# A change to a kernel

A Trainium2 kernel in Tile. Each change is traced through the code before it is run; then its result is given, and at the end why.

## The inputs

The reference program's inputs, by name, type and shape:

~~~text
x: float32 [8192, 32]
src: int32 [262144]
dst: int32 [262144]
edge_attr_32: float32 [262144, 32]
edge_attr_4: float32 [262144, 4]
edge_type_64: int32 [262144]
edge_weight: float32 [262144]
L0_gnn_weight: float32 [64, 32, 32]
L3_gnn_W1: float32 [32, 64]
L3_gnn_b1: float32 [64]
L3_gnn_W2: float32 [64, 256]
L3_gnn_b2: float32 [256]
L3_gnn_si_w0: float32 [8, 8]
L3_gnn_si_w1: float32 [8, 8]
~~~

## The kernel

This version passes the check below. Parts that the changes do not touch are left out, as marked.

~~~python
from contextlib import ExitStack
import numpy as np
import concourse.bacc as bacc
import concourse.bass as bass
import concourse.tile as tile
from concourse import mybir
from concourse._compat import with_exitstack
from concourse.bass_utils import run_bass_kernel_spmd
from concourse.masks import make_identity
FP = mybir.dt.float32
BF = mybir.dt.bfloat16
I32 = mybir.dt.int32
AF = mybir.ActivationFunctionType
OP = mybir.AluOpType
AX = mybir.AxisListType
PSUM = bass.MemoryType.PSUM
DRAM = bass.MemoryType.DRAM
P = 128
N = 8192
E = 262144
D = 32
R = 64
NB = N // P
EPS = 1e-5
ALPHA = 0.25
C110 = 1.0 / np.sqrt(3.0)
SI = 1.0 / np.sqrt(8.0)
TT = E // P
GT = 8
GG = TT // GT
WS = N // GG
WT = 32
LC = 8
NC = E // P
TG = 4
GE = TG * P
NPAD = NB * GE
NSLOT = E + NPAD
NG = NSLOT // GE
SG = 8
NSG = NG // SG
ST = SG * TG
NT = NSLOT // P
W = 40
BC = 16
CH = 64
CC = 512
NCC = P * D // CC
def ready(c):
    return min(GG, 4 * (LC * (c + 1) - 1) + 5)
def made_by(g):
    return min(CB, max(0, (g - 8 + 1) * CB // SP1))
RATE = lambda g: 1.5
# ... lines 54 to 86 left out
class Flow:
    def __init__(self, tc, engine, name):
        self.e, self.n, self.seen = engine, 0, {}
        self.sem = tc.alloc_semaphore(f"{name}_done")
    def after(self, *marks):
        for sem, n in filter(None, marks):
            if self.seen.get(id(sem), 0) < n:
                self.e.wait_ge(sem, n)
                self.seen[id(sem)] = n
        return self.e
    def mark(self, ins):
        ins.then_inc(self.sem, 1)
        self.n += 1
        self.seen_self = self.n
        return (self.sem, self.n)
class Landing:
    def __init__(self, tc, name):
        self.sem, self.n = tc.alloc_semaphore(name), 0
    def add(self, ins):
        ins.then_inc(self.sem, 16)
        self.n += 16
        return (self.sem, self.n)
    def mark(self):
        return (self.sem, self.n)
MS = 64
RG = 4
NU = N // 8
CB = 256
WB = 4
AW = 41200
NQ1 = 8
NC1 = 32
SP1 = GG - 8 - 4
U8 = mybir.dt.uint8
@with_exitstack
def in_order(ctx: ExitStack, tc, x, a, w0, w1, b1, w2, si, keep):
    nc = tc.nc
    dram = ctx.enter_context(tc.tile_pool(name="fdram", bufs=1, space=DRAM))
    const = ctx.enter_context(tc.tile_pool(name="fconst", bufs=1))
    pool = ctx.enter_context(tc.tile_pool(name="fps", bufs=1, space=PSUM))
    m = {}
    m["ytab"] = dram.tile([N * R, D], FP, name="fytab")
    m["xtab"] = dram.tile([N, D], FP, name="fxtab")
    m["hist"] = dram.tile([GG + 4, 8, 16], FP, name="fhist")
    for k in range(2):
        m[f"amat{k}"] = dram.tile([NC1 // 2, NQ1, P * 2048 + 2304], FP, name=f"famat{k}")
    m["cmat"] = dram.tile([CB, P, 2048], U8, name="fcmat")
    def sb(name, shape, dt=FP):
        m[name] = const.tile(shape, dt, name="f_" + name)
# ... lines 136 to 140 left out
    sb("iota_s", [P, P])
    sb("iota_b", [P, 16], BF)
    sb("pair", [P, P, 2], BF)
    sb("stack", [P, D])
    sb("upper", [P, P])
    sb("small", [P, 8])
    sb("lnf", [P, 3, LC * D])
    sb("lns", [P, 4, LC])
    sb("arena", [P, AW])
    m["bank"] = pool.tile([P, 8, 512], FP, name="bank")
    res = keep.tile([P, NB, D], FP, name="x_a")
    m["x_a"] = res
    bad = keep.tile([1, 1], I32, name="bad")
    with tc.tile_critical():
        raw_layers(tc, x, a, w0, w1, b1, w2, si, m, bad)
    return res, bad
def raw_layers(tc, x, a, w0, w1, b1, w2, si, m, bad):
    nc = tc.nc
    PE, V, A, G, S = (Flow(tc, e, n) for e, n in ((nc.tensor, "pe"), (nc.vector, "dve"), (nc.scalar, "act"),
                                                  (nc.gpsimd, "pool"), (nc.sync, "sp")))
    bank, arena = m["bank"], m["arena"]
    x_a, x_b, src, row, rel = (m[k] for k in ("x_a", "x_b", "src", "row", "rel"))
    ident, shift, stack, small = (m[k] for k in ("ident", "shift", "stack", "small"))
# ... lines 164 to 166 left out
    class Carve:
        def __init__(self, at=0):
            self.at = at
        def __call__(self, *shape, dt=FP, parts=P):
            n = int(np.prod(shape))
            words = n // {BF: 2, U8: 4}.get(dt, 1)
            v = arena[:parts, self.at:self.at + words]
            if dt != FP:
                v = v.bitcast(dt)
            self.at += words
            assert self.at <= AW, self.at
            if len(shape) == 2:
                v = v.rearrange("p (a b) -> p a b", b=shape[1])
            elif len(shape) == 3:
                v = v.rearrange("p (a b c) -> p a b c", b=shape[1], c=shape[2])
            elif len(shape) == 4:
                v = v.rearrange("p (a b c d) -> p a b c d", b=shape[1], c=shape[2], d=shape[3])
            return v
    def load(q, sem, dest, source):
        return Landing(tc, sem).add(q.e.dma_start(dest, source))
    def now(f):
        return (f.sem, f.n)
    def own(f, ins):
        mk = f.mark(ins)
        f.after(mk)
        return mk
    cut = Carve()
    meta_l = cut(P, 32, dt=BF)
    meta_k = cut(P, 32, dt=BF)
    meta_w = cut(P, 32)
    oh_l = cut(2, 8, P, 2, dt=BF)
    oh_k = cut(2, 8, 4 * 64, 2, dt=BF).rearrange("p b k (w s) r -> p b k w s r", s=64)
    w_p = cut(3, WB * 16, dt=BF)
    w_r = cut(2, WB * 16)
    st_c = cut(2, 4, 2, 256, dt=U8)
    sums1 = cut(2, 256)
    assert cut.at <= 16384
    slot1 = [arena[:, 16384 + 2048 * k:16384 + 2048 * (k + 1)] for k in range(8)]
    cut = Carve(16384)
    st_a = cut(2, 8, 4 * 64).rearrange("p b z (q h w) -> p b z q h w", q=4, h=2)
    cut = Carve(20992)
    rel_b = cut(TT, dt=BF)
    xr = cut(2, GT * D)
    cut = Carve(16384 + 6 * 2048)
    xg = cut(4, WT, D)
    oh = cut(4, GT // 2, P, 2, dt=BF)
    xp = cut(4, GT, 3, D, dt=BF)
    win = cut(64, D)
    y1 = cut(NB, D)
# ... lines 216 to 222 left out
    cut = Carve()
    oh_lo = cut(16 * GT, 16, 16, dt=BF)
    oh_hi = [cut(8 * GT, 16, 8, dt=BF)]
    dg = cut
    dg4, pre, idx, idx2 = dg(4, 64), dg(2, 64), dg(64, dt=I32), dg(64, dt=I32)
    NY = 5
    ys = cut(NY, 4, 512)
    w0_s = cut(R * D)
    xT = cut(NB // 4, P)
    oh_hi.append(cut(8 * GT, 16, 8, dt=BF))
    mask = cut(16, 16)
    c16 = cut(16, 16)
# ... lines 235 to 237 left out
    digits = x_b.rearrange("p d f -> p (d f)")
    hi_b = digits[:, 0:TT // 2].bitcast(BF)
    lo_b = digits[:, TT // 2:TT].bitcast(BF)
    iota = bank[:, 7, 0:P]
    iota2 = bank[:, 7, 0:P].bitcast(BF).rearrange("p (c r) -> p c r", r=2)
    w_ps = bank[:, 7, P:P + 3 * WB * 8]
    wv_ = w_ps.bitcast(BF).rearrange("p (c n) -> p c n", c=3)
    x_ps = bank[:, 7, 2 * P:2 * P + GT * D]
    dsti = rel.bitcast(I32)
# ... lines 247 to 268 left out
    own(G, G.e.affine_select(out=mask, in_=mask, compare_op=OP.is_ge, fill=0.0, base=0,
                             pattern=[[0, 16], [-8, 16]], channel_multiplier=1))
# ... lines 271 to 288 left out
    def beginnings():
# ... lines 290 to 345 left out
        f = 0
        while k < 64:
            V.e.tensor_copy(pre[:, 1 - f, 0:k], pre[:, f, 0:k])
            own(V, V.e.tensor_add(pre[:, 1 - f, k:], pre[:, f, k:], pre[:, f, 0:64 - k]))
# ... lines 350 to 352 left out
        PE.after(vm, g3, cm)
        pm = PE.mark(PE.e.matmul(bank[:, 6, 0:1], upper, pre[:, f, 63:64], start=True, stop=True))
        V.after(pm)
        own(V, V.e.tensor_copy(small[:, 7:8], bank[:, 6, 0:1]))
        own(V, V.e.tensor_scalar(idx, pre[:, 1 - f, :], small[:, 7:8], None, op0=OP.add))
# ... lines 358 to 363 left out
        for k in range(64):
            if k % 4 == 0 and k:
                for _ in range(2 if k < 48 else 1):
                    yield
                G.after(now(PE))
# ... lines 369 to 372 left out
        V.e.tensor_reduce(ok[:, 0:1], rel, AX.X, OP.max)
        own(V, V.e.tensor_reduce(ok[:, 1:2], rel, AX.X, OP.min))
        own(V, V.e.tensor_scalar(ok[:, 0:1], ok[:, 0:1], float(P - 1), None, op0=OP.is_gt))
        own(V, V.e.tensor_scalar(ok[:, 1:2], ok[:, 1:2], 0.0, ok[:, 0:1], op0=OP.is_lt, op1=OP.max))
# ... lines 377 to 381 left out
        PE.after(om)
        pm = PE.mark(PE.e.matmul(bank[0:1, 6, 8:9], ok[:, 3:4], small[:, 1:2], start=True, stop=True))
        V.after(pm)
        own(V, V.e.tensor_copy(bad, bank[0:1, 6, 8:9]))
    def indirect(dest, table, ix):
        return G.e.indirect_dma_start(out=dest, out_offset=None, in_=table,
                                      in_offset=bass.IndirectOffsetOnAxis(ap=ix, axis=0))
    PE.after(x_in, w_in, g1, g3)
# ... lines 390 to 394 left out
    for j in range(NB // 4):
        for c in range(4):
# ... lines 397 to 400 left out
            for h in range(2):
# ... lines 402 to 404 left out
                for q in (2 * h, 2 * h + 1):
                    ins = PE.e.matmul(bank[:, 2 * b + q % 2, :], xT[q * D:(q + 1) * D, j, :],
                                      w0_s[q * D:(q + 1) * D, c * 512:(c + 1) * 512], start=True, stop=True)
                pm = PE.mark(ins)
                Q = A if busy or h == 0 else V
                Q.after(pm, ld.mark() if ld.n else None)
                o, yp = ys[:, u, 2 * h:2 * h + 2, :], bank[:, 2 * b:2 * b + 2, :]
                freed[b] = Q.mark(Q.e.tensor_copy(o, yp) if Q is V else Q.e.activation(o, yp, AF.Copy))
            S.after(freed[(n - 2) % 3], freed[b])
            ld.add(S.e.dma_start(ytab[j * 4 * P * R:(j + 1) * 4 * P * R, :].rearrange(
# ... lines 415 to 418 left out
    TP = 8
    g_ld = [[Landing(tc, f"gath{k}_{n}") for n in range(WT // TP)] for k in range(4)]
    LAG = 2
# ... lines 422 to 424 left out
    def gathers(table, ix, s, t0=0, n=WT):
# ... lines 426 to 428 left out
        for t in range(t0, t0 + n):
            ld = g_ld[k][t // TP]
            if t % TP == 0:
                G.after(taken[k][t // TP])
                if len(under_way) >= LAG:
                    G.after(under_way[-LAG])
            indirect(xg[:, k, t, :], table[:, :], ix[:, s * WT + t:s * WT + t + 1]).then_inc(ld.sem, 16)
            ld.n += 16
            if t % TP == TP - 1:
                under_way.append(ld.mark())
        return k, under_way[-(WT // TP):]
    lnf, lns = m["lnf"], m["lns"]
    x_st = Landing(tc, "st_x")
    ln_last = [None]
    def normalize(l, c, acc, pm, x_in, x_out, x3=None, more=None):
        ds = slice(c * LC, (c + 1) * LC)
        y, yc, sq = (lnf[:, k].rearrange("p (d f) -> p d f", f=D) for k in range(3))
        V.after(pm, ln_last[0])
        read = own(V, V.e.tensor_add(y, acc.rearrange("p (d f) -> p d f", f=D), x_in[:, ds, :]))
        if more is not None:
            own(V, V.e.tensor_add(y, y, more[:, ds, :]))
        own(V, V.e.tensor_reduce(lns[:, 0], y, AX.X, OP.add))
        own(V, V.e.tensor_scalar(lns[:, 1], lns[:, 0], 1.0 / D, None, op0=OP.mult))
        vm = V.mark(V.e.tensor_sub(yc, y, lns[:, 1, :, None].to_broadcast([P, LC, D])))
        A.after(vm)
        V.after(A.mark(A.e.activation(sq, yc, AF.Square)))
# ... lines 455 to 457 left out
        xo = x_out[:, ds, :]
        ln_last[0] = V.mark(V.e.tensor_tensor(xo, yc, lns[:, 3, :, None].to_broadcast([P, LC, D]), op=OP.mult))
        if x3 is not None:
            r1, r2 = y, sq
            V.after(ln_last[0])
            own(V, V.e.tensor_copy(x3[:, ds, 0:D], xo))
            own(V, V.e.tensor_sub(r1, xo, x3[:, ds, 0:D]))
            own(V, V.e.tensor_copy(x3[:, ds, D:2 * D], r1))
            own(V, V.e.tensor_sub(r2, r1, x3[:, ds, D:2 * D]))
            ln_last[0] = V.mark(V.e.tensor_copy(x3[:, ds, 2 * D:], r2))
        if l == 2:
            S.after(ln_last[0])
            x_st.add(S.e.dma_start(xtab.rearrange("(d p) f -> p d f", p=P)[:, ds, :], xo))
        return read
    def windows(c, acc, free):
        d0 = c * LC
        todo = []
        for j in [0, 1, 2, 3, -2, -1, 4]:
            lo, hi = 0, LC
            while 4 * (d0 + lo) + j < 0:
                lo += 1
            while 4 * (d0 + hi - 1) + j >= GG:
                hi -= 1
            if lo < hi:
                todo.append((j, lo, hi))
        nw = win.shape[1] // 4
        wv = win.rearrange("p (d j) f -> p d j f", j=4)
        PE.after(*free)
        pieces = []
        for j, lo, hi in todo:
            g0 = (4 * (d0 + lo) + j) // 4 % nw
            cutat = lo + min(hi - lo, nw - g0)
            pieces.append((j, lo, cutat, g0))
            if cutat < hi:
                pieces.append((j, cutat, hi, 0))
        for n, (j, lo, hi, g0) in enumerate(pieces):
            ins = PE.e.matmul(acc[:, lo * D:hi * D].rearrange("p (d f) -> p d f", f=D),
                              shift[:, P - WS * j:2 * P - WS * j], wv[:, g0:g0 + hi - lo, j % 4, :],
                              start=(n == 0), stop=(n == len(pieces) - 1))
        return PE.mark(ins)
    def pairs(o, c, v):
        n = v.shape[-1] // 2
        return V.e.tensor_tensor(o, iota2[:, None, 0:c].to_broadcast([P, n, c, 2]),
                                 v.rearrange("p (n r) -> p n r", r=2)[:, :, None, :].to_broadcast([P, n, c, 2]),
                                 op=OP.is_equal)
    def one_hot(o, t, n):
        return V.e.tensor_tensor(o, iota[:, None, :].to_broadcast([P, n, P]),
                                 rel[:, t:t + n, None].to_broadcast([P, n, P]), op=OP.is_equal)
    def slots():
# ... lines 507 to 519 left out
        PE.after(vm)
        free = [None] * 4
        n = 0
        for f, dest in ((0, meta_l), (1, meta_k), (2, meta_w)):
            for k4 in range(8):
                b = n % 4
                n += 1
                PE.after(free[b])
                for k in range(4):
                    kp = 4 * k4 + k
                    ins = PE.e.transpose(bank[:, 3 + b, k * P:(k + 1) * P],
                                         rg[:, 2 * kp:2 * kp + 2, :, f].rearrange("p h s -> p (h s)"), ident)
                pm = PE.mark(ins)
                A.after(pm)
                free[b] = A.mark(A.e.activation(dest[:, :, 4 * k4:4 * k4 + 4].rearrange("p n k -> p k n"),
                                                bank[:, 3 + b, :].rearrange("p (k n) -> p k n", n=P), AF.Copy))
        return now(A)
    oh_used = [None, None]
    pair_free = [None, None]
# ... lines 539 to 541 left out
    def matrices(i):
# ... lines 543 to 565 left out
        for q in range(4):
# ... lines 567 to 570 left out
            for j in range(4):
                for h in range(2):
# ... lines 573 to 578 left out
                    ins = PE.e.matmul(o[:, 1], lo_, hi_[:, 3], start=False, stop=True)
            pm = PE.mark(ins)
            A.after(pm, st_ld[b].mark() if q == 0 and st_ld[b].n else None)
            A.e.activation(st_c[:, b, q], two[:, :, 0:256], AF.Copy)
            pair_free[u] = am = A.mark(A.e.activation(
                st_a[:, b, :, q].rearrange("p z h w -> p h z w"),
                two[:, :, 256:512].rearrange("p h (z w) -> p h z w", w=32), AF.Copy))
        oh_used[b] = pm
        S.after(am)
        st_ld[b].add(S.e.dma_start(amat[i // 128][i // 8 % 16, :, 0:P * 2048].rearrange("z (p w) -> p z w", w=2048)[:, :, 256 * (i % 8):256 * (i % 8 + 1)],
                                   st_a[:, b].rearrange("p z q h w -> p z (q h w)")))
        stored[i] = st_ld[b].add(S.e.dma_start(cmat[i], st_c[:, b].rearrange("p u h c -> p (u h c)")))
    order1 = plan()
    first_of = {}
    for n, (_, c, z, f, l) in enumerate(order1):
        first_of.setdefault(c, n)
    n_in = len(order1)
    got = [max([z + 1 for _, c, z, _, _ in order1 if c == k], default=0) for k in range(NC1)]
    late = [(c, z) for c in range(NC1) for z in range(got[c], NQ1)]
    items = [(c, z) for _, c, z, _, _ in order1] + late
    m_ld = [Landing(tc, f"ld_m{k}") for k in range(8)]
    land1, used1, loaded = {}, {}, [0]
    acc_free = [None]
    sums1_free = [None, None]
    turns = [0]
    turned = []
    added = []
    normed = {}
    def slot_of(n):
        r = n - n_in
        if r < 3:
            return 3 + n % 3, n - 3
        order = [3 + (n_in + k) % 3 for k in range(3)] + [0, 1, 2, 6, 7]
        return order[r % 8], (n - 8 if r >= 8 else None)
    def load1(n, *more):
        c, z = items[n]
        k, before = slot_of(n)
        S.after(stored[8 * c + 6], stored[8 * c + 7], used1.get(before), *more)
        land1[n] = m_ld[k].add(S.e.dma_start(slot1[k], amat[c // 16][c % 16, z, 0:P * 2048].rearrange("(p w) -> p w", w=2048)))
    def pump():
        while loaded[0] < len(items) and loaded[0] < n_in + 3:
            n = loaded[0]
            c, z = items[n]
            if made < 8 * (c + 1) or (n >= 3 and n - 3 not in used1):
                break
            load1(n)
            loaded[0] += 1
    def products(n, acc, first, last):
        c, z = items[n]
        k = slot_of(n)[0]
        PE.after(land1[n], normed[z])
        mv = slot1[k].rearrange("p (u h s j) -> p s u h j", h=2, s=8, j=4)
        for s in range(8):
            q = s % 4
            ins = PE.e.matmul(acc[q * D:(q + 1) * D, :].rearrange("p (u h j) -> p u h j", h=2, j=4),
                              x_b[:, 8 * z + s, :], mv[:, s], start=(first and s < 4), stop=(last and s >= 4),
                              tile_position=(0, q * D))
        used1[n] = pm = PE.mark(ins)
        return pm
    def take(dest, acc, pm, *free):
        A.after(pm, *free)
        return A.mark(A.e.activation(dest.rearrange("p (u j h) -> p u h j", h=2, j=4),
                                     acc.rearrange("p (u h j) -> p u h j", h=2, j=4), AF.Copy))
    def turn_back():
        while turned:
            c, k, am = turned.pop(0)
            PE.after(am)
            for d in range(2):
                ins = PE.e.matmul(bank[:, 6, 256 + d * D:256 + (d + 1) * D], sums1[:, k, d * P:(d + 1) * P], stack,
                                  start=True, stop=True)
            sums1_free[k] = tm = PE.mark(ins)
            added.append((c, tm))
    def add_up():
        while added:
            c, tm = added.pop(0)
            V.after(tm)
            o, v = y1[:, 2 * c:2 * c + 2, :], bank[:, 6, 256:256 + 2 * D].rearrange("p (d f) -> p d f", f=D)
            acc_free[0] = own(V, V.e.tensor_copy(o, v) if c not in begun1 else V.e.tensor_add(o, v, o))
            begun1.add(c)
    begun1 = set()
    def layer1(g):
        while order1 and order1[0][0] == g:
            _, c, z, first, last = order1.pop(0)
            n = n_in - len(order1) - 1
            PE.after(acc_free[0])
            pm = products(n, bank[:, 6, 0:256], first, last)
            pump()
            if last:
                k = turns[0] % 2
                turns[0] += 1
                turned.append((c, k, take(sums1[:, k], bank[:, 6, 0:256], pm, sums1_free[k])))
        pump()
    NS = TT // WT
    NO = 4
# ... lines 673 to 678 left out
    FIRST = 8
# ... lines 680 to 682 left out
    AHEAD = 12
# ... lines 684 to 687 left out
    def fetch_rows(g, h, let):
        if g < GG:
            G.after(let)
            gathers(ytab, row, g * GT // WT, g * GT % WT + h * GT // 2, GT // 2)
            if h == 1:
                landed[g] = under_way[-1]
    def parts(g):
# ... lines 695 to 706 left out
        prev_parts[0] = V.mark(V.e.tensor_tensor(part[2], tf(r), tf(x_ps), op=OP.subtract))
        return prev_parts[0]
    def bank_out(n):
        V.after(sums_of[per * n + per - 1])
        agg_free[n % 2] = vm = V.mark(V.e.tensor_reduce(
            win[:, per * n % 64:per * n % 64 + per, :], bank[:, n % 2, 0:per * 3 * D].rearrange("p (g c f) -> p g f c", c=3, f=D),
            AX.X, OP.add))
        return vm
    prev_parts = [None]
    for g in range(AHEAD):
        for h in range(2):
            fetch_rows(g, h, None)
    for g in range(GG + 2):
        if g >= 2 and (g - 2) % per == per - 1:
            vm = bank_out((g - 2) // per)
            while done < NB // LC and ready(done) <= g - 1:
                acc = bank[:, (g - 2) // per % 2, 0:LC * D]
                agg_free[(g - 2) // per % 2] = vm = normalize(0, done, acc, windows(done, acc, (vm,)), x_a, x_b)
                normed[done] = ln_last[0]
                done += 1
        if g >= GG:
# ... lines 728 to 734 left out
        if c == 0:
            PE.after(agg_free[bk])
        for t in range(GT):
            ins = PE.e.matmul(bank[:, bk, 3 * c * D:3 * (c + 1) * D], oh[:, h, t // 2, :, t % 2],
                              xp[:, g % 4, t].rearrange("p c f -> p (c f)"), start=(t == 0), stop=(t == GT - 1))
        oh_free[h] = sums_of[g] = PE.mark(ins)
        turn_back()
        fetch_rows(g + AHEAD, 0, sums_of[g])
        if g >= FIRST:
            upto = min(CB, (g - FIRST + 1) * CB // SP1)
            while made < upto:
                matrices(made)
                made += 1
        add_up()
        fetch_rows(g + AHEAD, 1, now(PE))
        layer1(g)
    cut = Carve(32768)
    x3 = cut(NB, 3 * D, dt=BF)
    sums = cut(2, 512)
    TOP = cut.at
    si_s, sis = cut(P), cut(P)
    zx = cut(2, P)
    assert cut.at <= end0 - NB * D
    z = row.bitcast(FP).rearrange("p (d f) -> p d f", f=D)
    end = (now(PE), now(V), now(A), stored[CB - 2], stored[CB - 1])
    V.after(now(PE), now(A))
    A.after(now(PE), now(V))
    turn_back()
    add_up()
    for c in range(NC1):
        if c not in begun1:
            V.e.memset(y1[:, 2 * c:2 * c + 2, :], 0.0)
    cast = {}
    c_ld = [Landing(tc, f"ld_cm{k}") for k in range(2)]
    land = {}
    u8 = [arena[:, 8192 * k:8192 * (k + 1)].bitcast(U8) for k in range(2)]
    ring = [arena[:, 16384 + 4096 * k:16384 + 4096 * (k + 1)].bitcast(BF) for k in range(4)]
    def bring(c):
        if c < 16:
            S.after(*(cast[c - 2][-1] if c >= 2 else end))
            land[32 + c] = c_ld[c % 2].add(S.e.dma_start(u8[c % 2].rearrange("p (i w) -> p i w", w=2048),
                                                         cmat[16 * c:16 * (c + 1)].rearrange("i p w -> p i w")))
    while loaded[0] < min(len(items), n_in + 8):
        load1(loaded[0], *end)
        loaded[0] += 1
    PE.after(ln_last[0], acc_free[0])
    sum_bank = [None, None]
    sum_free = [None, None]
    out_free = [None, None]
    pend = None
    outs = [0]
    zm = V.mark(V.e.memset(si_s, 0.0))
    S.after(zm)
    si_ld = Landing(tc, "ld_si")
    for q in range(4):
        si_in = si_ld.add(S.e.dma_start(si_s[q * D:(q + 1) * D, q * D:(q + 1) * D], si))
    zf = [None, None]
    own_part = [None]
    zx_in = {}
    def self_part(j):
        xv = x_b[:, 4 * j:4 * j + 4, :].rearrange("p d f -> p (d f)")
        u = j % 2
        if j == 0:
            V.after(si_in)
            own_part[0] = V.mark(V.e.tensor_scalar(sis, si_s, float(SI), None, op0=OP.mult))
        PE.after(ln_last[0], zf[u], own_part[0])
        tm = PE.mark(PE.e.transpose(bank[:, 4 + u, 0:P], xv, ident))
        A.after(tm)
        zx_in[j] = A.mark(A.e.activation(zx[:, u], bank[:, 4 + u, 0:P], AF.Copy))
    def self_rest(j):
        xv = x_b[:, 4 * j:4 * j + 4, :].rearrange("p d f -> p (d f)")
        u = j % 2
        PE.after(zx_in[j], zf[1 - u])
        V.after(PE.mark(PE.e.matmul(bank[:, 6, 0:P], zx[:, u], sis, start=True, stop=True)))
        zf[u] = V.mark(V.e.tensor_add(z[:, 4 * j:4 * j + 4, :].rearrange("p d f -> p (d f)"), bank[:, 6, 0:P], xv))
    def turn(l, c, n, am):
        nb = 2 if l == 1 else 4
        kk = 128 if l == 1 else 96
        o = outs[0] % 2
        d0 = c * nb % LC
        PE.after(am, out_free[o] if d0 == 0 else None)
        for d in range(nb):
            ins = PE.e.matmul(bank[:, 2 + o, (d0 + d) * D:(d0 + d + 1) * D], sums[0:kk, n % 2, d * P:(d + 1) * P],
                              stack[0:kk, :], start=True, stop=True)
        sum_free[n % 2] = pm = PE.mark(ins)
        if d0 + nb == LC:
            out_free[o] = normalize(l, c * nb // LC, bank[:, 2 + o, 0:LC * D], pm, x_b if l == 1 else x_a,
                                    x_a if l == 1 else x_b, x3 if l == 1 else None,
                                    y1 if l == 1 else None)
            outs[0] += 1
    ring_free = [None] * 4
    SHARE = (0, 48, 104, 128)
    def widen(c):
        if c >= 16:
            return
        cast[c] = []
        v = u8[c % 2].rearrange("p (u r) -> p u r", r=256)
        for k in range(4):
            o = ring[k].rearrange("p (u r) -> p u r", r=64)
            ms = []
            for e, F in enumerate((V, A, G)):
                us = slice(SHARE[e], SHARE[e + 1])
                F.after(land[32 + c], ring_free[k])
                src_, dst_ = v[:, us, 64 * k:64 * (k + 1)], o[:, us, :]
                ms.append(F.mark(F.e.activation(dst_, src_, AF.Copy) if F is A else F.e.tensor_copy(dst_, src_)))
            cast[c].append(ms)
    n = n_in
    for c in range(NC1):
        b = c % 2
        PE.after(sum_bank[b])
        for e in range(got[c], NQ1):
            pm = products(n, bank[:, b, 0:256], e == got[c], e == NQ1 - 1)
            if n + 8 < len(items):
                load1(n + 8)
            n += 1
        sum_bank[b] = am = take(sums[:, b, 0:256], bank[:, b, 0:256], pm, sum_free[b])
        if pend:
            turn(*pend)
        pend = (1, c, c, am)
    bring(0)
    bring(1)
    turn(*pend)
    for k in range(4):
        ring_free[k] = pm
    widen(0)
    PE.after(ln_last[0])
    lag = []
    self_todo, self_open = [], []
    for c in range(16):
        n = 32 + c
        b = n % 2
        if len(lag) > 1:
            c0 = lag[0][1]
            turn(*lag.pop(0))
            if c0 % 2 == 1:
                self_todo += [c0 - 1, c0]
        for j in self_open:
            self_rest(j)
        self_open = [j for j in self_todo if j < c - 3][:2]
        for j in self_open:
            self_todo.remove(j)
            self_part(j)
        PE.after(sum_bank[b])
        for k in range(4):
            PE.after(*cast[c][k])
            mv = ring[k].rearrange("p (u s j) -> p s u j", s=16, j=4)
            for s in range(16):
                ins = PE.e.matmul(bank[0:96, b, 0:512].rearrange("p (u j) -> p u j", j=4), x3[:, 16 * k + s, :], mv[:, s],
                                  start=(k == 0 and s == 0), stop=(k == 3 and s == 15))
            ring_free[k] = pm = PE.mark(ins)
        bring(c + 2)
        widen(c + 1)
        A.after(pm, sum_free[b])
        sum_bank[b] = am = A.mark(A.e.activation(
            sums[0:96, b, 0:512].rearrange("p (u j h) -> p u h j", h=2, j=4),
            bank[0:96, b, 0:512].rearrange("p (u h j) -> p u h j", h=2, j=4), AF.Copy))
        lag.append((2, c, n, am))
    for x in lag:
        turn(*x)
        if x[1] % 2 == 1:
            self_todo += [x[1] - 1, x[1]]
    free = [now(PE), now(V), now(A), now(G)]
    for j in self_open:
        self_rest(j)
# ... lines 899 to 904 left out
    taken[:] = [[None] * (WT // TP) for _ in range(4)]
    G.after(*free)
    w1_s = cut(64)
    b1_s = cut(1)
# ... lines 909 to 916 left out
    MW = 344
    NP, NO = 6, 6
# ... lines 919 to 924 left out
    assert cut.at <= TOP
    S.after(*free)
    V.after(*free)
    own(V, V.e.tensor_copy(iota, iota_s))
    c_ld = Landing(tc, "ld_c")
# ... lines 930 to 939 left out
    NQ = TT // 4
    G.after(x_st.mark())
    batch = {}
    def fetch(s):
        k = s % 3
        S.after(ef_free[k], sh_free[k])
        e_in = e_ld[k].add(S.e.dma_start(ef[:, k], a["ea32"][:, 2 * s:2 * s + 2, :]))
        s_in = s_ld[k].add(S.e.dma_start(sh[:, k].rearrange("p t c -> p (t c)"),
                                         a["ea4"][:, 4 * s * WT:4 * (s + 1) * WT]))
        batch[s] = dict(e=e_in, s=s_in)
    AHEAD = 8
    rows = {}
    factor = {}
    def fetch_rows(q):
        if q < NQ:
            G.after(quad.get(q - AHEAD, {}).get("w"))
            rows[q // 2] = gathers(xtab, src, q // 8, q % 8 * 4, 4)
# ... lines 957 to 980 left out
    fetch(2)
    PE.after(*free)
    A.after(*free)
    A.after(c_in, hm)
    h_free = None
    w_free = [zf[0], zf[1]]
    agg_free = [None, None]
    quad = {}
# ... lines 989 to 991 left out
    def w_bank():
        k = nxt[0] % 2
        nxt[0] += 1
        return k, bank[:, 3 + 2 * k:5 + 2 * k, :].rearrange("p b (h c) -> p (b h) c", c=256)
    def hidden(q):
        s = q // 8
        k = s % 3
        PE.after(batch[s]["e"], quad.get(q - 1, {}).get("h", h_free))
        for h in range(2):
            r = q % 4 + h
            ins = PE.e.matmul(bank[64 * h:64 * h + 64, 2, :], w1_s[r * D:(r + 1) * D, :],
                              ef[r * D:(r + 1) * D, k, (q % 8) // 4, :], start=True, stop=True,
                              tile_position=(r * D, 64 * h))
        pm = PE.mark(ins)
        if q % 8 == 6:
            ef_free[k] = pm
        for h in range(2):
            A.after(pm, quad.get(q + h - 4, {}).get("w"))
            quad[q + h] = dict(h=A.mark(A.e.activation(hs[0:64, (q + h) % 4], bank[64 * h:64 * h + 64, 2, :], AF.Relu,
                                                       bias=b1_s[64 * h:64 * h + 64])))
    for q in range(AHEAD):
        fetch_rows(q)
    factors(0)
    PE.after(c_in, *zf)
    hidden(0)
    for q in range(NQ + LAG3 + 2):
# ... lines 1018 to 1028 left out
        if 0 <= c < NQ:
            g = c // 2
            PE.after(quad[c + 2]["v"], agg_free[g % 2] if c % 2 == 0 else None)
            for t in range(4):
                ins = PE.e.matmul(bank[:, g % 2, 0:MW], oh[:, c % NO, t, :], p[:, c % NP, t, :],
# ... lines 1034 to 1069 left out
        if ins is not None:
            d = V.mark(ins)
            if q < NQ + 2:
                quad.setdefault(q, {})["v"] = d
            if q < NQ:
                w_free[k] = d
# ... lines 1076 to 1083 left out
        if 0 <= c < NQ and c % 2 == 1:
# ... lines 1085 to 1092 left out
            agg_free[g % 2] = gm
            while done < NB // LC and ready(done) <= g + 1:
                k, wp = w_bank()
                acc = bank[:, 3 + 2 * k, 0:LC * D]
                w_free[k] = normalize(3, done, acc, windows(done, acc, (w_free[k], gm)), z, x_a)
                done += 1
@with_exitstack
def any_order(ctx: ExitStack, tc, x, src, dst, ea32, ea4, et, ew, w0, w1, b1, w2, si, out):
    nc = tc.nc
    V, A, G, T = nc.vector, nc.scalar, nc.gpsimd, nc.tensor
    dram = ctx.enter_context(tc.tile_pool(name="dram", bufs=1, space=DRAM))
    const = ctx.enter_context(tc.tile_pool(name="const", bufs=1))
    recs = dram.tile([NSLOT, W], FP, name="recs")
    ytab = dram.tile([N * R, D], FP, name="ytab")
    xtabs = [dram.tile([N, D], FP, name=f"xtab{i}") for i in range(3)]
    parts = [dram.tile([NG, P, D], FP, name=f"parts{i}") for i in range(4)]
    ident = const.tile([P, P], FP, name="ident")
    make_identity(nc, ident)
    iota_n = const.tile([P, P], FP, name="iota_n")
    G.iota(iota_n, pattern=[[1, P]], base=0, channel_multiplier=0, allow_small_or_imprecise_dtypes=True)
    iota_p = const.tile([P, 1], FP, name="iota_p")
    G.iota(iota_p, pattern=[[0, 1]], base=0, channel_multiplier=1, allow_small_or_imprecise_dtypes=True)
    eps = const.tile([P, 1], FP, name="eps")
    V.memset(eps, EPS)
    ones_f = const.tile([P, P], FP, name="ones_f")
    V.memset(ones_f, 1.0)
    gsel = const.tile([P, 5, NB], FP, name="gsel")
    with ExitStack() as ph:
        big = ph.enter_context(tc.tile_pool(name="big", bufs=1))
        wk = ph.enter_context(tc.tile_pool(name="wk", bufs=2))
        rp = ph.enter_context(tc.tile_pool(name="rp", bufs=3))
        ps = ph.enter_context(tc.tile_pool(name="ps", bufs=1, space=PSUM))
        dst_i = big.tile([P, NC], I32, name="dst_i")
        nc.sync.dma_start(dst_i, dst.rearrange("(p c) -> p c", p=P))
        src_i = big.tile([P, NC], I32, name="src_i")
        A.dma_start(src_i, src.rearrange("(p c) -> p c", p=P))
        et_i = big.tile([P, NC], I32, name="et_i")
        A.dma_start(et_i, et.rearrange("(p c) -> p c", p=P))
        ew_s = big.tile([P, NC], FP, name="ew_s")
        nc.sync.dma_start(ew_s, ew.rearrange("(p c) -> p c", p=P))
        bk_i = big.tile([P, NC], I32, name="bk_i")
        V.tensor_scalar(bk_i, dst_i, 7, None, op0=OP.arith_shift_right)
        bk = big.tile([P, NC], BF, name="bk")
        V.tensor_copy(bk, bk_i)
        lo_i = big.tile([P, NC], I32, name="lo_i")
        V.tensor_scalar(lo_i, dst_i, 127, None, op0=OP.bitwise_and)
        cnt = big.tile([P, NB], FP, name="cnt")
        for b in range(NB):
            eq = wk.tile([P, NC], BF, name="eq")
            V.tensor_scalar(eq, bk, float(b), None, op0=OP.is_equal, op1=OP.add, accum_out=cnt[:, b:b + 1])
        upper = big.tile([P, P], FP, name="upper")
        V.tensor_scalar(upper, iota_n, iota_p, None, op0=OP.is_gt)
        upper_b = big.tile([P, P], BF, name="upper_b")
        V.tensor_copy(upper_b, upper)
        ones_b = big.tile([P, P], BF, name="ones_b")
        V.memset(ones_b, 1.0)
        def groups_of(shape, n, name):
            i = big.tile(shape, I32, name=name + "_i")
            V.tensor_scalar(i, n, float(GE - 1), None, op0=OP.add)
            j = big.tile(shape, I32, name=name + "_j")
            V.tensor_scalar(j, i, GE.bit_length() - 1, None, op0=OP.arith_shift_right)
            f = big.tile(shape, FP, name=name)
            V.tensor_copy(f, j)
            return f
        nb_ps = ps.tile([NB, P], FP, name="pa")
        T.matmul(nb_ps, cnt, ones_f, start=True, stop=True)
        pg = groups_of([NB, P], nb_ps, "pg")
        gs_ps = ps.tile([P, NB], FP, name="pa")
        T.matmul(gs_ps, pg, upper[:NB, :NB], start=True, stop=True)
        gstart = big.tile([P, NB], FP, name="gstart")
        V.tensor_copy(gstart, gs_ps)
        ge_ps = ps.tile([P, NB], FP, name="pa")
        T.matmul(ge_ps, pg, ident[:NB, :NB], start=True, stop=True)
        gend = big.tile([P, NB], FP, name="gend")
        V.tensor_add(gend, gstart, ge_ps)
        gid = big.tile([P, 5], FP, name="gid")
        G.iota(gid, pattern=[[P, 5]], base=0, channel_multiplier=1, allow_small_or_imprecise_dtypes=True)
        for c in range(5):
            lt = big.tile([P, NB], FP, name="lt")
            V.tensor_scalar(lt, gend, gid[:, c:c + 1], None, op0=OP.is_gt)
            V.scalar_tensor_tensor(gsel[:, c, :], gstart, gid[:, c:c + 1], lt, op0=OP.is_le, op1=OP.mult)
        nn_ps = ps.tile([P, 1], FP, name="pa")
        cnt2 = big.tile([P, NB, 2], FP, name="cnt2")
        V.tensor_copy(cnt2, cnt[:, :, None].to_broadcast([P, NB, 2]))
        T.matmul(nn_ps, cnt2.rearrange("p b h -> p (b h)"), ones_f[:, :1], start=True, stop=True)
        pn = big.tile([P, 2], FP, name="pn")
# ... lines 1179 to 1181 left out
        half = big.tile([P, NB, 2], FP, name="half")
        G.iota(half, pattern=[[2, NB], [0, 2]], base=0, channel_multiplier=0, allow_small_or_imprecise_dtypes=True)
        par_i = big.tile([P, 1], I32, name="par_i")
        G.iota(par_i, pattern=[[0, 1]], base=0, channel_multiplier=1)
        par_j = big.tile([P, 1], I32, name="par_j")
        V.tensor_scalar(par_j, par_i, 1, None, op0=OP.bitwise_and)
        par = big.tile([P, 1], FP, name="par")
        V.tensor_copy(par, par_j)
        even = big.tile([P, 1], FP, name="even")
        V.tensor_scalar(even, par, -1.0, 1.0, op0=OP.mult, op1=OP.add)
        m2 = big.tile([P, P], FP, name="m2")
        V.tensor_scalar(m2, half.rearrange("p b h -> p (b h)"), iota_p, even, op0=OP.is_gt, op1=OP.mult)
        pre_ps = ps.tile([P, 2], FP, name="pa")
        T.matmul(pre_ps, m2, pn, start=True, stop=True)
        pre = big.tile([P, 2], FP, name="pre")
        V.tensor_copy(pre, pre_ps)
        tot_ps = ps.tile([P, 1], FP, name="pa")
        T.matmul(tot_ps, even.to_broadcast([P, P]), pn[:, 0:1], start=True, stop=True)
        sc = big.tile([P, 8], FP, name="sc")
# ... lines 1201 to 1203 left out
        bix = big.tile([P, 1], FP, name="bix")
# ... lines 1205 to 1211 left out
        jv = big.tile([P, half_ge], FP, name="jv")
        G.iota(jv, pattern=[[1, half_ge]], base=0, channel_multiplier=0, allow_small_or_imprecise_dtypes=True)
        V.tensor_scalar(s_(7), par, float(half_ge), None, op0=OP.mult)
        jw = big.tile([P, half_ge], FP, name="jw")
        V.tensor_scalar(jw, jv, s_(7), None, op0=OP.add)
        used = big.tile([P, half_ge], FP, name="used")
        V.tensor_scalar(used, jw, s_(1), s_(6), op0=OP.is_lt, op1=OP.mult)
        ppos = big.tile([P, half_ge], I32, name="ppos")
        V.scalar_tensor_tensor(ppos, jw, s_(5), used, op0=OP.add, op1=OP.add)
        prec = big.tile([P, W], FP, name="prec")
        V.memset(prec, 0.0)
        V.memset(prec[:, 2:3], float(P))
        def scatter(pos, rec):
            st = G.indirect_dma_start(
                out=recs[:, :], out_offset=bass.IndirectOffsetOnAxis(ap=pos, axis=0), in_=rec, in_offset=None)
            tc.declare_no_dep(st.ins, group="recs", reason="each edge has a row of its own")
            tc.add_to_no_dep_group("recs", st.ins)
        iota_b = big.tile([P, NB, BC], BF, name="iota_b")
        G.iota(iota_b, pattern=[[1, NB], [0, BC]], base=0, channel_multiplier=0, allow_small_or_imprecise_dtypes=True)
        before = big.tile([P, BC, BC], BF, name="before")
        V.tensor_tensor(before, iota_n[:, :BC, None].to_broadcast([P, BC, BC]),
                        iota_n[:, None, :BC].to_broadcast([P, BC, BC]), op=OP.is_gt)
        w0_s = big.tile([D, R * D], FP, name="w0_s")
        nc.sync.dma_start(w0_s, w0)
        x_t = big.tile([P, NB, D], FP, name="x_t")
        A.dma_start(x_t, x.rearrange("(j p) d -> p j d", p=P))
        def table(j):
            tp = ps.tile([D, P], FP, name="pt")
            T.transpose(tp, x_t[:, j, :], ident)
            xT = wk.tile([D, P], FP, name="xT")
            A.activation(xT, tp, AF.Copy)
            yp = ps.tile([P, R * D], FP, name="py")
            for k in range(4):
                T.matmul(yp[:, k * 512:(k + 1) * 512], xT, w0_s[:, k * 512:(k + 1) * 512], start=True, stop=True)
            ys = wk.tile([P, R * D], FP, name="ys")
            A.activation(ys, yp, AF.Copy)
            nc.sync.dma_start(ytab[j * P * R:(j + 1) * P * R, :].rearrange("(p r) d -> p (r d)", p=P), ys)
        run = wk.tile([P, NB], FP, name="run")
# ... lines 1250 to 1252 left out
        for ch in range(NC // CH):
            cs = slice(ch * CH, (ch + 1) * CH)
            e32 = rp.tile([P, CH, D], FP, name="e32", bufs=2)
            nc.sync.dma_start(e32, ea32_v[:, cs, :])
            e4 = rp.tile([P, CH, 4], FP, name="e4", bufs=2)
            A.dma_start(e4, ea4_v[:, cs, :])
            rec = rp.tile([P, CH, W], FP, name="rec")
# ... lines 1260 to 1267 left out
            pw = wk.tile([P, nk, BC, BC], BF, name="pw")
# ... lines 1269 to 1273 left out
            pos = wk.tile([P, nk, BC], FP, name="pos")
            V.tensor_reduce(pos, pw, AX.X, OP.add)
            sel = wk.tile([P, nk, BC], FP, name="sel")
            for k in range(nk):
                oh = wk.tile([P, NB, BC], BF, name="oh")
                V.tensor_tensor(oh, iota_b, bkc[:, k, None, :].to_broadcast([P, NB, BC]), op=OP.is_equal)
                s = wk.tile([P, NB], BF, name="s")
                with nc.allow_low_precision(reason="whole numbers up to 16"):
                    V.tensor_reduce(s, oh, AX.X, OP.add)
                pp = ps.tile([P, 2, NB], FP, name="pp", bufs=2)
                T.matmul(pp[:, 0], upper_b, s, start=True, stop=True)
                T.matmul(pp[:, 1], ones_b, s, start=True, stop=True)
                base = wk.tile([P, NB], FP, name="base")
                V.tensor_add(base, run, pp[:, 0])
                nrun = wk.tile([P, NB], FP, name="run")
                V.tensor_add(nrun, run, pp[:, 1])
                run = nrun
                pr = wk.tile([P, NB, BC], FP, name="pr")
                V.tensor_tensor(pr, oh, base[:, :, None].to_broadcast([P, NB, BC]), op=OP.mult)
                V.tensor_reduce(sel[:, k], pr.rearrange("p b c -> p c b"), AX.X, OP.add)
            posi = wk.tile([P, CH], I32, name="posi", bufs=3)
# ... lines 1295 to 1301 left out
    keep = ctx.enter_context(tc.tile_pool(name="keep", bufs=1))
    meta = keep.tile([P, NT, 4], FP, name="meta")
    xa = keep.tile([NB, P * D], FP, name="xa")
    xb = keep.tile([NB, P * D], FP, name="xb")
    nc.sync.dma_start(xa, x.rearrange("(b n) d -> b (n d)", b=NB))
    recs_v = recs.rearrange("(g p t) w -> p g (t w)", p=P, t=TG)
    def gather(dest, table, idx):
        G.indirect_dma_start(out=dest, out_offset=None, in_=table,
                             in_offset=bass.IndirectOffsetOnAxis(ap=idx, axis=0))
    def layer(l, table, x_in, x_out):
        with ExitStack() as ph:
            sb = ph.enter_context(tc.tile_pool(name=f"sb{l}", bufs=2))
            pst = ph.enter_context(tc.tile_pool(name=f"ps{l}", bufs=1, space=PSUM))
            if l == 3:
                w1_s = sb.tile([P, TG, 64], FP, name="w1_s", bufs=1)
# ... lines 1317 to 1319 left out
                b1_s = sb.tile([64, 1], FP, name="b1_s", bufs=1)
                nc.sync.dma_start(b1_s, b1)
                w2_s = sb.tile([65, 256], FP, name="w2_s", bufs=1)
                nc.sync.dma_start(w2_s, w2)
                hts = []
                for k in range(3):
                    h = sb.tile([65, TG, P], FP, name=f"h{k}", bufs=1)
                    V.memset(h[64:65], 1.0)
                    hts.append(h)
            for g in range(NSG):
                ts = slice(g * ST, (g + 1) * ST)
                gs = slice(g * SG, (g + 1) * SG)
                if l in (0, 3):
                    rc = sb.tile([P, ST, W], FP, name="rc", bufs=3)
# ... lines 1334 to 1336 left out
                idx = sb.tile([P, ST], I32, name="idx", bufs=3)
                V.tensor_copy(idx, meta[:, ts, 1 if l == 0 else 0])
                xg = sb.tile([P, ST, D], FP, name="xg", bufs=3)
                for t in range(ST):
                    gather(xg[:, t, :], table[:, :], idx[:, t:t + 1])
                if l == 1:
                    msg = sb.tile([P, ST, D], FP, name="msg")
                    V.tensor_tensor(msg, xg, meta[:, ts, 3:4].to_broadcast([P, ST, D]), op=OP.mult)
                elif l == 3:
                    msg = edge_products(sb, pst, g, rc, xg, w1_s, b1_s, w2_s, hts)
                else:
                    msg = xg
                agg = pst.tile([P, SG, D], FP, name="agg", bufs=2)
                for q in range(SG):
                    oh = sb.tile([P, TG, P], FP, name="oh", bufs=4)
# ... lines 1352 to 1356 left out
                ag = sb.tile([P, SG, D], FP, name="ag")
                A.activation(ag, agg, AF.Copy)
                A.dma_start(parts[l][gs].rearrange("g n d -> n g d"), ag)
        with ExitStack() as ph:
            sb = ph.enter_context(tc.tile_pool(name=f"ln{l}", bufs=2))
            pst = ph.enter_context(tc.tile_pool(name=f"lnps{l}", bufs=2, space=PSUM))
            pv = parts[l].rearrange("g n d -> g (n d)")
            if l == 3:
                si_s = sb.tile([P, P], FP, name="si_s", bufs=1)
# ... lines 1366 to 1368 left out
                sis = sb.tile([P, P], FP, name="sis", bufs=1)
                V.tensor_scalar(sis, si_s, float(SI), None, op0=OP.mult)
            for c in range(NCC):
                cs = slice(c * CC, (c + 1) * CC)
                nn = CC // D
                pt = sb.tile([P, 5, CC], FP, name="pt")
                nc.sync.dma_start(pt[:, 0:4, :], pv[0:4 * P, cs].rearrange("(a p) f -> p a f", p=P))
                A.dma_start(pt[0:NG - 4 * P, 4, :], pv[4 * P:, cs])
                acc = pst.tile([NB, CC], FP, name="acc")
                for a in range(5):
                    k = P if a < 4 else NG - 4 * P
                    T.matmul(acc, gsel[:k, a, :], pt[:k, a, :], start=(a == 0), stop=(a == 4))
                y = sb.tile([NB, nn, D], FP, name="y")
                yf = y.rearrange("b n d -> b (n d)")
                V.tensor_add(yf, acc, x_in[:, cs])
                if l == 3:
                    xt_p = pst.tile([P, 4, NB], FP, name="xt_p")
                    for q in range(4):
                        T.transpose(xt_p[:, q, :], x_in[:, c * CC + q * P:c * CC + (q + 1) * P], ident[:NB, :NB])
                    xt = sb.tile([P, 4, NB], FP, name="xt")
                    A.activation(xt, xt_p, AF.Copy)
                    sip = pst.tile([NB, CC], FP, name="sip")
# ... lines 1391 to 1393 left out
                st = sb.tile([NB, 4, nn], FP, name="st")
                V.tensor_reduce(st[:, 0], y, AX.X, OP.add)
                V.tensor_scalar(st[:, 1], st[:, 0], 1.0 / D, None, op0=OP.mult)
                yc = sb.tile([NB, nn, D], FP, name="yc")
                V.tensor_sub(yc, y, st[:, 1, :, None].to_broadcast([NB, nn, D]))
                sq = sb.tile([NB, nn, D], FP, name="sq")
                A.activation(sq, yc, AF.Square)
                V.tensor_reduce(st[:, 2], sq, AX.X, OP.add)
                sd = sb.tile([NB, nn], FP, name="sd")
# ... lines 1403 to 1408 left out
    def edge_products(sb, pst, g, rc, xg, w1_s, b1_s, w2_s, hts):
        sh = sb.tile([P, ST, 4], FP, name="sh")
        V.tensor_scalar(sh, rc[:, :, 4:8], ALPHA, None, op0=OP.mult)
        shc = sb.tile([P, ST, 3], FP, name="shc")
        V.tensor_scalar(shc, rc[:, :, 5:8], float(ALPHA * C110), None, op0=OP.mult)
        v = xg[:, :, 8:].rearrange("p t (i m) -> p t i m", m=3)
        a0 = sb.tile([P, ST, 16], FP, name="a0")
        V.tensor_tensor(a0[:, :, 0:8], xg[:, :, 0:8], sh[:, :, 0:1].to_broadcast([P, ST, 8]), op=OP.mult)
        vs = sb.tile([P, ST, 8, 3], FP, name="vs")
        V.tensor_tensor(vs, v, shc[:, :, None, :].to_broadcast([P, ST, 8, 3]), op=OP.mult)
        V.tensor_reduce(a0[:, :, 8:16], vs, AX.X, OP.add)
        vm = sb.tile([P, ST, 3, 8], FP, name="vm")
        V.tensor_tensor(vm.rearrange("p t m i -> p t (m i)").rearrange("p t (m i) -> p t i m", i=8), v,
                        sh[:, :, None, 0:1].to_broadcast([P, ST, 8, 3]), op=OP.mult)
        msg = sb.tile([P, ST, D], FP, name="msg")
        red = sb.tile([P, ST, 4, 8], FP, name="red")
        ea = sb.tile([P, ST * D], FP, name="ea")
        A.activation(ea.rearrange("p (t f) -> p t f", f=D), rc[:, :, 8:], AF.Copy)
        for q in range(SG):
            qs = slice(q * TG, (q + 1) * TG)
            ef_p = pst.tile([P, P], FP, name="ef_p")
            T.transpose(ef_p, ea[:, q * P:(q + 1) * P], ident)
            ef = sb.tile([P, P], FP, name="ef")
            A.activation(ef, ef_p, AF.Copy)
            h_p = pst.tile([64, TG, P], FP, name="h_p")
# ... lines 1434 to 1437 left out
            w_p = pst.tile([P, TG, 256], FP, name="w_p", bufs=2)
            for t in range(TG):
                T.matmul(w_p[:, t, :], h[:, t, :], w2_s, start=True, stop=True)
            p0 = sb.tile([P, TG, 8, 16], FP, name="p0")
# ... lines 1442 to 1444 left out
            p1 = sb.tile([P, TG, 4, 64], FP, name="p1")
# ... lines 1446 to 1453 left out
        tm = sb.tile([P, ST, 8, 3], FP, name="tm")
# ... lines 1455 to 1464 left out
def gnn_kernel(ctx: ExitStack, tc, x, src, dst, ea32, ea4, et, ew, w0, w1, b1, w2, si, laid, out):
    nc = tc.nc
    keep = ctx.enter_context(tc.tile_pool(name="result", bufs=1))
    res, bad = in_order(tc, x, laid, w0, w1, b1, w2, si, keep)
    n_bad = nc.values_load(bad[0:1, 0:1], min_val=0, max_val=P)
    with tc.If(n_bad == 0) as fits:
        nc.sync.dma_start(out.rearrange("(d p) f -> p d f", p=P), res)
    with fits.Else():
        any_order(tc, x, src, dst, ea32, ea4, et, ew, w0, w1, b1, w2, si, out)
def kernel(**inputs):
# ... lines 1475 to 1494 left out
    rec = np.concatenate([rec, np.tile(np.array([0, N, 0], np.int32), (MS, 1))]).view(np.float32).reshape(-1, RG * 3)
# ... lines 1496 to 1501 left out
    args = [nc.dram_tensor(k, v.shape, mybir.dt.from_np(v.dtype), kind="ExternalInput").ap()
            for k, v in arrays.items()]
    more = {k[5:]: nc.dram_tensor(k, v.shape, mybir.dt.from_np(v.dtype), kind="ExternalInput").ap()
            for k, v in laid.items()}
    out = nc.dram_tensor("out_x", (N, D), FP, kind="ExternalOutput").ap()
# ... lines 1507 to 1511 left out
~~~

## The check

Each version is built for the chip and then run in the instruction-level simulator with its race detector on. The run must end, and the outputs must be finite and agree with the reference within bounds. A version can fail by a data race, a semaphore race, a deadlock, NaN or inf, wrong values, a read of memory that it has not written, or a refusal by the build. The simulator fills memory that was never written with NaN and refuses most reads of bytes that still belong to an earlier tile. Tile gives a tile its slot at its first write; tiles of one tag take their slots in the order in which the code first writes them, while other ready work may be reordered; a deadlock over slots is found when the kernel is built.

## Change 1, to the kernel above

~~~diff
--- before.py
+++ after.py
@@ -608,8 +608,8 @@
         r = n - n_in
         if r < 3:
             return 3 + n % 3, n - 3
-        order = [3 + (n_in + k) % 3 for k in range(3)] + [0, 1, 2, 6, 7]
-        return order[r % 8], (n - 8 if r >= 8 else None)
+        order = [3 + (n_in + k) % 3 for k in range(3)] + [0, 1, 2]
+        return order[r % 6], (n - 6 if r >= 6 else None)
     def load1(n, *more):
         c, z = items[n]
         k, before = slot_of(n)
@@ -756,27 +756,29 @@
     zx = cut(2, P)
     assert cut.at <= end0 - NB * D
     z = row.bitcast(FP).rearrange("p (d f) -> p d f", f=D)
+    turn_back()
+    add_up()
     end = (now(PE), now(V), now(A), stored[CB - 2], stored[CB - 1])
     V.after(now(PE), now(A))
     A.after(now(PE), now(V))
-    turn_back()
-    add_up()
     for c in range(NC1):
         if c not in begun1:
             V.e.memset(y1[:, 2 * c:2 * c + 2, :], 0.0)
     cast = {}
     c_ld = [Landing(tc, f"ld_cm{k}") for k in range(2)]
     land = {}
-    u8 = [arena[:, 8192 * k:8192 * (k + 1)].bitcast(U8) for k in range(2)]
-    ring = [arena[:, 16384 + 4096 * k:16384 + 4096 * (k + 1)].bitcast(BF) for k in range(4)]
-    def bring(c):
+    u8 = [arena[:, k:k + 8192].bitcast(U8) for k in (0, 16384)]
+    ring = [arena[:, k:k + 4096].bitcast(BF) for k in (8192, 12288, 28672, 24576)]
+    def bring(c, *free):
         if c < 16:
-            S.after(*(cast[c - 2][-1] if c >= 2 else end))
+            S.after(*(cast[c - 2][-1] if c >= 2 else free))
             land[32 + c] = c_ld[c % 2].add(S.e.dma_start(u8[c % 2].rearrange("p (i w) -> p i w", w=2048),
                                                          cmat[16 * c:16 * (c + 1)].rearrange("i p w -> p i w")))
-    while loaded[0] < min(len(items), n_in + 8):
+    while loaded[0] < min(len(items), n_in + 6):
         load1(loaded[0], *end)
         loaded[0] += 1
+    bring(0, *end)
+    G.after(*end)
     PE.after(ln_last[0], acc_free[0])
     sum_bank = [None, None]
     sum_free = [None, None]
@@ -797,7 +799,7 @@
         if j == 0:
             V.after(si_in)
             own_part[0] = V.mark(V.e.tensor_scalar(sis, si_s, float(SI), None, op0=OP.mult))
-        PE.after(ln_last[0], zf[u], own_part[0])
+        PE.after(normed2[j // 2], zf[u], own_part[0])
         tm = PE.mark(PE.e.transpose(bank[:, 4 + u, 0:P], xv, ident))
         A.after(tm)
         zx_in[j] = A.mark(A.e.activation(zx[:, u], bank[:, 4 + u, 0:P], AF.Copy))
@@ -822,14 +824,17 @@
                                     x_a if l == 1 else x_b, x3 if l == 1 else None,
                                     y1 if l == 1 else None)
             outs[0] += 1
+            if l == 2:
+                normed2[c * nb // LC] = ln_last[0]
+    normed2 = {}
     ring_free = [None] * 4
     SHARE = (0, 48, 104, 128)
-    def widen(c):
+    def widen(c, ks=range(4)):
         if c >= 16:
             return
-        cast[c] = []
+        cast.setdefault(c, [])
         v = u8[c % 2].rearrange("p (u r) -> p u r", r=256)
-        for k in range(4):
+        for k in ks:
             o = ring[k].rearrange("p (u r) -> p u r", r=64)
             ms = []
             for e, F in enumerate((V, A, G)):
@@ -844,19 +849,19 @@
         PE.after(sum_bank[b])
         for e in range(got[c], NQ1):
             pm = products(n, bank[:, b, 0:256], e == got[c], e == NQ1 - 1)
-            if n + 8 < len(items):
-                load1(n + 8)
+            if n + 6 < len(items):
+                load1(n + 6)
             n += 1
         sum_bank[b] = am = take(sums[:, b, 0:256], bank[:, b, 0:256], pm, sum_free[b])
         if pend:
             turn(*pend)
         pend = (1, c, c, am)
-    bring(0)
-    bring(1)
+        if c == NC1 // 2:
+            widen(0, range(3))
+    bring(1, pm)
     turn(*pend)
-    for k in range(4):
-        ring_free[k] = pm
-    widen(0)
+    ring_free[3] = pm
+    widen(0, [3])
     PE.after(ln_last[0])
     lag = []
     self_todo, self_open = [], []
~~~

### Trace

1. The diff, in order.
 - `slot_of`: the late ring drops from eight slots to six, `[..3 of 3,4,5..] + [0, 1, 2]`, with predecessor `n - 6`.
 - `turn_back()` and `add_up()` move above `end` and above the V/A waits. They touch sums1, bank 6 and y1.
 - `u8` and `ring` get new arena offsets, and `bring` takes its waits as arguments.
 - The preload goes to `n_in + 6`; `bring(0, *end)` moves up; `G.after(*end)` is new.
 - `self_part` waits `normed2[j // 2]` instead of `ln_last[0]`, and `turn` fills `normed2`.
 - `widen` takes `ks`, and `cast` uses setdefault.
 - The layer-1 loop loads `n + 6`, and at c == 16 runs `widen(0, range(3))`. After the loop come `bring(1, pm)`, `ring_free[3] = pm` and `widen(0, [3])`.

2. Arena map in words per partition.
 - First carve: meta_l 0–2048, meta_k –4096, meta_w –8192, oh_l –10240, oh_k –14336, w_p –14432, w_r –14560, st_c –15584, sums1 –16096.
 - slot1[k] starts at 16384 + 2048k. st_a is 16384–20480, rel_b 20992–22016, xr –22528.
 - xg is 28672–32768, which is slots 6 and 7. Then oh –34816, xp –36352, win –38400, y1 –40448.
 - New: u8[0] 0–8192, ring[0] 8192–12288, ring[1] 12288–16384, u8[1] 16384–24576 (slots 0–3), ring[3] 24576–28672 (slots 4, 5), ring[2] 28672–32768.
 - The six late slots cover 16384–28672. Hence u8[0] and ring[0..2] are disjoint from them, while u8[1] and ring[3] overlap them. x3 starts at 32768, so ring[2] stops just below it.

3. Does the six-slot rotation reuse a slot too soon? For r = 0,1,2 the slot is 3 + n%3 with predecessor n-3, and the order list gives the same three slots. For r = 3,4,5 the slots are 0,1,2 with predecessor None; these are issued by `load1(loaded[0], *end)`, and `end` holds the last PE, V, A and both last stores, so st_a, rel_b and xr are finished. For r = 6 the slot equals that of r = 0 and the predecessor is n-6. In the loop `load1(n + 6)` comes after `products(n, ...)` has set `used1[n]`, so the lookup is not None. A middle trip, r = 20: order[2], predecessor r = 14, also order[2]. At the tail, `n + 6 < len(items)` stops the loads. Each load waits for PE's use of the previous item, which waited for its landing, so `m_ld[k]` never has two loads in flight. Closed.

4. Does moving `turn_back()` expose bank 6? It does `PE.after(am)`, where am is A's copy out of bank 6 columns 0:256, and then writes columns 256:320. V's previous read there was awaited through `PE.after(acc_free[0])` before this chunk's products. `add_up` waits tm. So PE, A and V take turns on bank 6, and y1 is updated before the memset that tests `begun1`. The move also puts the read of sums1 (15584–16096, inside ring[1]) into `now(PE)`. Without it ring[1] would have raced; with it, this closes.

5. Who orders the early writes to ring[0..2] at c == 16, where `ring_free[k]` is still None? Earlier users of 8192–16384 include oh_l, oh_k, w_p, w_r, st_c and sums1, read by PE, the vector engines and the store DMAs.
 - V waited `now(PE), now(A)`; A waited `now(PE), now(V)`; G waits all of `end`.
 - Every engine also waits `land[32]`, whose DMA S issued after `end`, with `stored[CB - 2]` and `stored[CB - 1]` covering both st_c halves. Each landing is cumulative over its half, so older stores are included.
 - The DMA guide of the Trainium skill says the full count means all data landed, and these marks are full counts.
 For ring[2] the earlier content is xg: its gathers were consumed for the last aggregation, and the matmuls of that are inside `now(PE)`. Part of `parts` is left out, but any V or A read there precedes the exchanged waits. Closed.

6. Is u8[0] ready and safe? It overlays meta_l, meta_k and meta_w, last read by the matrix builders before `end`; `bring(0, *end)` waits for those. Its landing is c_ld[0] = 16. The next increment, `bring(2)`, waits `cast[0][-1]`, which is the k = 3 entry since `widen(0, [3])` appends last. Each engine's k = 3 cast follows its k = 0..2 casts; for GPSIMD each core takes its shares in order, so completion of the last instruction by all eight covers the earlier ones. Closed.

7. u8[1] and ring[3] lie on live slots. `bring(1, pm)` is placed after the loop; pm is the last products mark, and TensorE matmuls complete in program order per the Trainium skill's TensorE page. All loaded items were multiplied, so no load into slots 0–5 is still in flight. `ring_free[3] = pm` is awaited by V, A and G in `widen(0, [3])`. In the arena the remaining `turn(*pend)` touches sums, y1 and x3, none in these ranges. No overlap is left unordered.

8. Are the cast lists indexed correctly? `cast[0]` gets three entries, then one, giving k = 0..3; PE does `PE.after(*cast[c][k])`. For c = 1, `widen(1)` in trip 0 waits land[33] and `ring_free[k]`, all set by trip 0's four matmul groups. At c = 15, `bring(17)` does nothing and `widen(16)` returns. Good to the end.

9. Can queues deadlock? S order: late loads, bring(0), si after zm, then load1(n + 6) on used1, then bring(1) on pm. The casts at c == 16 wait only for land[32], already issued, so V, A and G proceed; PE needs takes and normalizes queued in order before or after them. PE's products need loads whose waits are on earlier products. No cycle.

10. Is `normed2[j // 2]` the right mark? In layer 2 nb = 4, so odd c ends a chunk: c = 1 writes `normed2[0]`, c = 15 writes `normed2[7]` from `ln_last[0]`, which with x3 None is V's write of x_b for that chunk. `self_todo += [c0 - 1, c0]` follows that turn, so j = 0, 1 look up key 0. Columns 4j..4j+4 of x_b lie in chunk j // 2. V's own later read of xv waits a PE mark that followed this wait. Did `ln_last` guard anything else? Banks 4 and 5 and zx reuse go through `zf[u]`; for j = 0, 1 the old users of banks 4/5 were A reads before `end`, covered by `PE.after(ln_last[0])` that stays after `widen(0, [3])`. `normed2 = {}` runs before any `turn` call. Lines 899–904 are left out, but every key exists by then.

11. Operands: the views are plain slices, u8[1] is 8192 words = 32768 bytes = 16 × 2048, and ring is 4096 words = 8192 BF. GPSIMD touches SBUF only. Layer 3 re-carves after `free`, which includes now(G). No illegal access appears.

12. Weighing: no fault was found. The riskiest new access is the early cast into ring[1], over sums1 and st_c, with no ring_free mark; it closes by the moved `turn_back()` together with the `end` waits and land[32]. The remaining risk is in left-out lines. The forecast is a pass.

Verdict before the run: it passes the check (chance of passing: 87 in 100).

### Result

The version passed the check. It also gave the right result on a Trainium2 chip.

## Why change 1 passed

A near version failed with a data race:

~~~text
RaceCondition: Single-core race (core 0)
WRITE(f_arena_86) without proper synchronization with prior op READ(f_arena_86) which is PE instruction #28954, but this WRITE is only synchronized with PE instructions through #28953.
Prior Instruction I-49700 :  PE Matmult wait:S[act_done]>=1294 out=[dt.float32@bank_87_set+3328:[[4096, 128], [1, 32]]] in=[dt.float32@f_stack_81_set:[[32, 128], [1, 32]], dt.float32@f_arena_86_set+15840:[[41200, 128], [1, 128]]] start_tensor_calc=True stop_tensor_calc=True tile_size=(128, 128) tile_position=(0, 0) 
[cut]
~~~

From that version to this one:

~~~diff
--- before.py
+++ after.py
@@ -757,9 +757,9 @@
     assert cut.at <= end0 - NB * D
     z = row.bitcast(FP).rearrange("p (d f) -> p d f", f=D)
+    turn_back()
+    add_up()
     end = (now(PE), now(V), now(A), stored[CB - 2], stored[CB - 1])
     V.after(now(PE), now(A))
     A.after(now(PE), now(V))
-    turn_back()
-    add_up()
     for c in range(NC1):
         if c not in begun1:
~~~

The tightest place is the early `widen(0, range(3))`, which fills ring[1] (words 12288–16384) while `ring_free` is still None. Those words hold `sums1` (15584–16096), which `turn_back()` reads. `G.after(*end)` and `land[32]` order the Pool cast only after what `end` contains. Taking `end` after `turn_back()` and `add_up()` puts the last `sums1` matmuls inside `now(PE)`.

The near version takes `end` first. Its message names PE #28954, reading arena word 15840 and writing bank word 3328. That is 15584 + 256, so `sums1[:, 1, 0:128]`, and 6·512 + 256, so bank 6 column 256: the d = 0 matmul of `turn_back`. The writer is ordered only through #28953.

The writer's line is cut. Pool's share of ring[1], u 104–128, covers 15616–16384, while V's share ends at 13824 and A's at 15616; so the Pool cast is the likely writer. V is ordered by `V.after(tm)` and A by its later takes; Pool has no such later wait on PE.

The rule, from code and message: a mark taken by `now(PE)` covers only what was issued before it.

The trace in hindsight. The forecast was right. Steps 4 and 5 decided it: step 4 stated that without the moved `turn_back()` ring[1] "would have raced", and the near version's run shows that race on `sums1`. The arena map, the slot rotation (20 % 6 = 14 % 6 = 2) and the `normed2` keys (c = 1 gives 0, c = 15 gives 7) recount correctly. Step 5 on xg rested on the left-out part of `parts`, since the printed aggregation matmul reads `xp`; step 10 on the old users of banks 4 and 5 rested partly on left-out lines of `matrices`. The checker's pass settles both for the simulator. The chip run gave the right result.

To carry over. When a change reuses a buffer early under a saved set of completion marks, check that the set is taken after the last reader of those bytes is issued, and test it for each writing engine, since others may be ordered by waits of their own.
